# Staging the row operand of the high/low split through a PSUM bank in all three layers, with one dense-unit bank fewer and layer-0 splits spread over two quads

A Trainium2 kernel in raw Bass, reviewed for correctness before it was run.

## The reference

~~~python
import numpy as np
import jax
import jax.numpy as jnp
def _softmax(x, axis=-1):
    return jax.nn.softmax(x, axis=axis)
def _gelu(x):
    return jax.nn.gelu(x, approximate=True)
def _silu(x):
    return jax.nn.silu(x)
def _sigmoid(x):
    return jax.nn.sigmoid(x)
def _layernorm(x, axis=-1, eps=1e-05):
    m = jnp.mean(x, axis=axis, keepdims=True)
    v = jnp.var(x, axis=axis, keepdims=True)
    return (x - m) / jnp.sqrt(v + eps)
def _scatter_add(tgt, idx, src, axis=0):
    return tgt.at[idx].add(src)
def _segment_sum(src, seg, n):
    return jax.ops.segment_sum(src, seg, n)
kernel_name = 'mk_gnn_resnorm_d1_gnn_r8_fce729'
def setup_inputs(seed: int=0):
    np.random.seed(seed)
    _w = jnp.asarray
    def _rec_inputs():
        import jax
        import jax.numpy as jnp
        _gk = jax.random.key(seed)
        x = -8.776e-05 + 1 * jax.random.normal(jax.random.fold_in(_gk, 1), (6250, 512), jnp.float32)
        _s = jax.random.randint(jax.random.fold_in(_gk, 2), (50000,), 0, 6250, jnp.int32)
        _d = jax.random.randint(jax.random.fold_in(_gk, 3), (50000,), 0, 6250, jnp.int32)
        _loop = jnp.arange(6250, dtype=jnp.int32)
        src = jnp.concatenate([_s, _d, _loop])
        dst = jnp.concatenate([_d, _s, _loop])
        _o = jnp.argsort(dst, stable=True)
        src = src[_o]
        dst = dst[_o]
        return (x, src, dst)
    x, src, dst = _rec_inputs()
    def _L0_gnn_setup():
        import jax, jax.numpy as jnp
        import numpy as np
        N_NODES = 1250
        N_EDGES = 20000
        D_IN = 512
        D_HID = 512
        D_OUT = 512
        def _gcn_norm(edge_index, n_nodes):
            loop = jnp.arange(n_nodes, dtype=edge_index.dtype)
            src = jnp.concatenate([edge_index[0], loop])
            dst = jnp.concatenate([edge_index[1], loop])
            deg = jax.ops.segment_sum(jnp.ones_like(dst, dtype=jnp.float32), dst, num_segments=n_nodes)
            dinv = jnp.where(deg > 0, jax.lax.rsqrt(jnp.maximum(deg, 1.0)), 0.0)
            norm = dinv[src] * dinv[dst]
            return (src, dst, norm)
        def _gcn_conv(x, W, b, src, dst, norm, n_nodes):
            xw = x @ W
            msg = xw[src] * norm[:, None]
            out = jax.ops.segment_sum(msg, dst, num_segments=n_nodes)
            return out + b
        key = jax.random.key(seed)
        ks = jax.random.split(key, 8)
        x = jax.random.normal(ks[0], (N_NODES, D_IN), dtype=jnp.float32)
        edge_index = jax.random.randint(ks[1], (2, N_EDGES), 0, N_NODES, dtype=jnp.int64)
        def glorot(k, fan_in, fan_out):
            s = jnp.sqrt(6.0 / (fan_in + fan_out))
            return jax.random.uniform(k, (fan_in, fan_out), dtype=jnp.float32, minval=-s, maxval=s)
        W1 = glorot(ks[2], D_IN, D_HID)
        W2 = glorot(ks[3], D_HID, D_OUT)
        W3 = glorot(ks[4], D_OUT, D_OUT)
        b1 = jnp.zeros((D_HID,), jnp.float32)
        b2 = jnp.zeros((D_OUT,), jnp.float32)
        b3 = jnp.zeros((D_OUT,), jnp.float32)
        return {'x': x, 'edge_index': edge_index, 'W1': W1, 'b1': b1, 'W2': W2, 'b2': b2, 'W3': W3, 'b3': b3}
    _L0_gnn_all = _L0_gnn_setup()
    _L0_gnn_in = {k: v for k, v in _L0_gnn_all.items() if k in ('W1', 'b1', 'W2', 'b2', 'W3', 'b3')}
    del _L0_gnn_all
    return {'x': x, 'src': src, 'dst': dst, 'L0_gnn_W1': _L0_gnn_in['W1'], 'L0_gnn_b1': _L0_gnn_in['b1'], 'L0_gnn_W2': _L0_gnn_in['W2'], 'L0_gnn_b2': _L0_gnn_in['b2'], 'L0_gnn_W3': _L0_gnn_in['W3'], 'L0_gnn_b3': _L0_gnn_in['b3']}
def reference(x, src, dst, L0_gnn_W1, L0_gnn_b1, L0_gnn_W2, L0_gnn_b2, L0_gnn_W3, L0_gnn_b3):
    import jax
    import jax.numpy as jnp
    def _L0_gnn_ref(x, edge_index, W1, b1, W2, b2, W3, b3):
        import jax, jax.numpy as jnp
        import numpy as np
        N_NODES = 1250
        N_EDGES = 20000
        D_IN = 512
        D_HID = 512
        D_OUT = 512
        def _gcn_norm(edge_index, n_nodes):
            loop = jnp.arange(n_nodes, dtype=edge_index.dtype)
            src = jnp.concatenate([edge_index[0], loop])
            dst = jnp.concatenate([edge_index[1], loop])
            deg = jax.ops.segment_sum(jnp.ones_like(dst, dtype=jnp.float32), dst, num_segments=n_nodes)
            dinv = jnp.where(deg > 0, jax.lax.rsqrt(jnp.maximum(deg, 1.0)), 0.0)
            norm = dinv[src] * dinv[dst]
            return (src, dst, norm)
        def _gcn_conv(x, W, b, src, dst, norm, n_nodes):
            xw = x @ W
            msg = xw[src] * norm[:, None]
            out = jax.ops.segment_sum(msg, dst, num_segments=n_nodes)
            return out + b
        n = x.shape[0]
        src, dst, norm = _gcn_norm(edge_index, n)
        h = _gcn_conv(x, W1, b1, src, dst, norm, n)
        h = _gcn_conv(h, W2, b2, src, dst, norm, n)
        h = _gcn_conv(h, W3, b3, src, dst, norm, n)
        return h
    edge_index = jnp.stack([src, dst])
    x = _layernorm(x + _L0_gnn_ref(x, edge_index, L0_gnn_W1, L0_gnn_b1, L0_gnn_W2, L0_gnn_b2, L0_gnn_W3, L0_gnn_b3), axis=-1)
    return x
_drawn_inputs = setup_inputs
def setup_inputs(seed=0):
    import zlib
    import numpy as np
    out = dict(_drawn_inputs(seed))
    spreads = {'L0_gnn_b1': (0.0, 0.1), 'L0_gnn_b2': (0.0, 0.1), 'L0_gnn_b3': (0.0, 0.1)}
    factors = {}
    for name, (base, spread) in spreads.items():
        noise = np.random.default_rng([zlib.crc32(name.encode()), seed]).standard_normal(out[name].shape)
        drawn = base * np.exp(spread * noise) if base else spread * noise
        out[name] = jnp.asarray(drawn.astype(out[name].dtype))
    for name, factor in factors.items():
        out[name] = (out[name] * factor).astype(out[name].dtype)
    return out
~~~

## The kernel before

This version passed the check below.

Parts that the change does not touch are left out, as marked.

~~~python
from contextlib import ExitStack
import concourse.bass as bass
from concourse import mybir
F32 = mybir.dt.float32
I32 = mybir.dt.int32
F32R = mybir.dt.float32r
BF16 = mybir.dt.bfloat16
U8 = mybir.dt.uint8
ALU = mybir.AluOpType
ACT = mybir.ActivationFunctionType
AX = mybir.AxisListType
P = 128
EPS = 1e-5
LAYERS = 3
CPQ = 4
QUADS = 4
CPS = CPQ * QUADS
LPG = 8
CPW = 3
CPG = CPW * CPQ
OFFSET = 10
RING_QUADS = 5
RING_ORDER = (2, 3, 0, 1, 4)
FIRST_LINES = 2
LATE_TILES = 17
EARLY_STORES = 5
STORE_QUADS = 7
DENSE = 19
DENSE_SPARE = 700
EARLY_DENSE = 8
PAIR = 2
# ... lines 32 to 34 left out
BOUNDARY = 3
FIRST_SOURCE = 20
BLOCK = 4
YSLOTS = 8
ASLOTS = 5
WIDE_SLOTS = 5
WINDOW = 5
WIN_EDGES = 128
HALVES = 2
HOTS = 3
HOT_AHEAD = 2
BANKS = 2
WIDE = 32
SPARE = 8 * P
AHEAD = 8 * P
FIRST_SOURCE0 = 19
NEAR = 64
BITS = 6
LINE = 912
LOW = 16
COUNTS = 8
def gcn_three_layers_resnorm(nc, x, src, dst, W1, b1, W2, b2, W3, b3, out):
    N, D = x.shape
    E = src.shape[0]
    FB = D // P
    TILES = -(-N // P)
    LAST = N - (TILES - 1) * P
    LIST_STEPS = -(-E // (P * CPS))
    LIST_GROUPS = LIST_STEPS * CPS // LPG
    LIST_CHUNKS = LIST_STEPS * CPS
    ROW_BLOCKS = -(-LIST_CHUNKS // P)
    COLS = ROW_BLOCKS * P
    FULL_ROWS = E // P
    FULL_BLOCKS = FULL_ROWS // P
    TAIL_ROWS = FULL_ROWS - FULL_BLOCKS * P
    TAIL_EDGES = E - FULL_ROWS * P
    X_BATCH = 4
    LAST_WHOLE = LAST - LAST % 16
    LAST_PARTS = [(0, LAST_WHOLE), (LAST_WHOLE, LAST - LAST_WHOLE)]
    NEAR_PARTS = [(0, P - 16), (P - 16, 15)]
    X_BATCHES = (TILES - 1) // X_BATCH
    LN_STEPS = 6
    NORM_STEPS = 3
    LAST_WINDOW = 20
    RES_FROM = 2
    W_STEPS = 4 * FB + 4
    W_EARLY = 3 * FB + 2
    GPB = LIST_GROUPS // COUNTS
    CPB = GPB * LPG
    MIDS = 2 * P // LOW
    EDGES = E - N
    USED = -(-EDGES // P)
    GROUPS = -(-(USED - OFFSET) // CPG)
    CHUNKS = OFFSET + GROUPS * CPG
    def dense_groups(tiles):
        return ((P * (EDGES // N) * tiles - DENSE_SPARE) // P - OFFSET) // CPG
    DENSE_GROUPS, EARLY_GROUPS = dense_groups(DENSE), dense_groups(EARLY_DENSE)
# ... lines 92 to 95 left out
    DENSE_EDGES = group_chunk(DENSE_GROUPS) * P
    DENSE_CHUNKS = group_chunk(DENSE_GROUPS) + DENSE
    EARLY_CHUNKS = group_chunk(EARLY_GROUPS) + EARLY_DENSE
# ... lines 99 to 102 left out
    FIRST = [EARLY_GROUPS, DENSE_GROUPS, DENSE_GROUPS]
    GROUP = [(layer, own) for layer in range(LAYERS) for own in range(FIRST[layer], GROUPS)]
    QUAD = [(g, a) for g, (layer, own) in enumerate(GROUP) for a in range(CPW) if quad_chunks(own, a)]
    ALL_GROUPS = len(GROUP)
    ALL_QUADS = len(QUAD)
    GROUP_AT = [sum(layer < l for layer, own in GROUP) for l in range(LAYERS + 1)]
    QUAD_AT = [sum(GROUP[g][0] < l for g, a in QUAD) for l in range(LAYERS + 1)]
    QUADS_TO = [sum(h <= g for h, a in QUAD) for g in range(ALL_GROUPS)]
    LAYER_QUADS = [QUAD_AT[l + 1] - QUAD_AT[l] for l in range(LAYERS)]
    DENSE_QUADS = LAYER_QUADS[1]
    BLOCKS = (TILES - 1) // BLOCK + 1
    UNITS = BLOCKS * DENSE
    WPT = -(-P // (HALVES * WINDOW))
    WINDOWS = DENSE * WPT
    PARTS_PER_TILE = HALVES * WPT
    WIN_PARTS = HALVES * WINDOWS
    WIN_BLOCKS = -(-WIN_PARTS // P)
    LAST_NODES = P - WINDOW * (PARTS_PER_TILE - 1)
    TILE_SHIFT = 15
    TILE_FACTOR = (1 << TILE_SHIFT) // PARTS_PER_TILE + 1
    WIDTH = TILES * WINDOW
    HALF = WIDTH // 2
    IOTA = HALF + P
    HOT = WIDTH + WIDTH % 2
    HALF_AT = 256
    TILES_UP = 1 << (TILES - 1).bit_length()
    WIN_AT = 11
    WIN_PACE = 4
    EARLY_WINDOWS = EARLY_DENSE * WPT
    REST_AT = WIN_AT + EARLY_WINDOWS // WIN_PACE + 1
    REST_QUADS = LAYER_QUADS[0] - REST_AT - 6
# ... lines 134 to 137 left out
    UNITS_FROM = 2
    UNITS_TO = [0, DENSE_QUADS - 5, DENSE_QUADS - LAST_WINDOW]
    LAST_TO = DENSE_QUADS - 3
    RING = STORE_QUADS * CPQ
    LOOP_TILES = [TILES - 2, TILES - 1, TILES - 1]
    WINDOWS_USED = GROUPS * CPQ
    CONSTS = 7
    def block_of(b):
        return [0] if b == 0 else list(range(BLOCK * (b - 1) + 1, BLOCK * b + 1))
    def source(k):
        return (FIRST_SOURCE + k) % TILES
    def unit_quads(layer):
# ... lines 150 to 153 left out
    UNIT_QUAD = [unit_quads(layer) for layer in range(LAYERS)]
# ... lines 155 to 160 left out
    LOAD_QUAD = [load_quads(quads) for quads in UNIT_QUAD]
    SPLIT_QUAD = [[-1, 0, 0, 1, 1] + [q + 2 for q in quads[BLOCK + 1:]] for quads in LOAD_QUAD]
    BLOCK_OF = [b for b in range(BLOCKS) for _ in block_of(b)]
    LAST_GROUP = [min(GROUPS - 1, group_with((P * (EDGES // N) * (t + 1) + SPARE - 1) // P)) for t in range(TILES)]
    def source0(k):
        return (FIRST_SOURCE0 + k) % TILES
    def pair_of(b):
        return range(PAIR * b, min(PAIR * b + PAIR, TILES))
    UNIT0_QUAD = [UNITS0_FROM + (UNITS0_TO - UNITS0_FROM) * u // UNITS0 for u in range(UNITS0)]
    LOAD0_QUAD = [UNITS0_FROM - 4 if b < 2 else UNIT0_QUAD[(b - 1) * EARLY_DENSE - 1] + 1 for b in range(PAIRS0)]
    SPLIT0_QUAD = [UNITS0_FROM - 2 if b < 2 else LOAD0_QUAD[b] + 1 for b in range(PAIRS0)]
    LAST_UNIT0_QUAD = UNIT0_QUAD[-1]
    def units0_at(q):
        return [u for u in range(UNITS0) if UNIT0_QUAD[u] == q]
    def splits0_at(q):
        return [k for k in range(TILES) if SPLIT0_QUAD[k // PAIR] == q]
    def units_at(layer, q):
        return [u for u in range(UNITS) if UNIT_QUAD[layer][u] == q]
    def splits_at(layer, q):
        return [k for k in range(TILES) if SPLIT_QUAD[layer][k] == q]
    def first_quad(layer, own):
        return QUAD.index((GROUP.index((layer, own)), 0)) - QUAD_AT[layer]
    def finish_quads(layer):
        if layer > 0:
            sparse = [(first_quad(layer, LAST_GROUP[t] + 1), 0, t) for t in range(DENSE, LOOP_TILES[layer])]
            return sorted(sparse + [(UNIT_QUAD[layer][UNITS - DENSE + t] + 1, 1, t) for t in range(DENSE)])
        ready = sorted([(first_quad(0, LAST_GROUP[t] + 1) + 2, 0, t) for t in range(EARLY_DENSE, LOOP_TILES[0])]
                       + [(UNIT0_QUAD[UNITS0 - EARLY_DENSE + t] + 3, 1, t) for t in range(EARLY_DENSE)])
        found, at = [], -2
        for q, late, t in ready:
# ... lines 191 to 193 left out
    FINISH = [finish_quads(layer) for layer in range(LAYERS)]
    TURN_OF = [{t: k for k, (q, late, t) in enumerate(finish)} for finish in FINISH]
    def finished_at(layer, q):
        return [t for at, late, t in FINISH[layer] if at == q]
    def window_quad(w):
        if w < EARLY_WINDOWS:
            return WIN_AT + w // WIN_PACE
        return REST_AT + REST_QUADS * (w - EARLY_WINDOWS) // (WINDOWS - EARLY_WINDOWS)
    def window_bank(w):
        return DENSE_BANKS[w % 2] if w < EARLY_WINDOWS else BUILD_BANK
    def touch_quad(layer, t):
        g = max(FIRST[layer], -(-(P * (EDGES // N) * (t - 1) - AHEAD - 1 - P * OFFSET) // (P * CPG)))
        return first_quad(layer, g + 1) if g + 1 < GROUPS else LAYER_QUADS[layer]
    def resident(layer, k):
        return k == 0 or source(k) >= DENSE and SPLIT_QUAD[layer][k] < touch_quad(layer, source(k))
    def resident0(k):
        return source0(k) >= EARLY_DENSE and SPLIT0_QUAD[k // PAIR] < touch_quad(0, source0(k))
    def residual_split(t):
        k = (t - FIRST_SOURCE) % TILES
        return SPLIT_QUAD[LAYERS - 1][k] if resident(LAYERS - 1, k) else -2
    def residual_quads():
        due = {t: at for at, late, t in FINISH[LAYERS - 1]}
        left, found = set(range(TILES)), []
        for j in range(TILES):
            q = RES_FROM + j * (UNITS_TO[LAYERS - 1] - RES_FROM) // TILES
            t = min((t for t in left if residual_split(t) < q), key=lambda t: (t == TILES - 1, due.get(t, DENSE_QUADS), t))
# ... lines 220 to 222 left out
    RESIDUAL = residual_quads()
    assert RESIDUAL[-1][1] == TILES - 1 and all(q < at for q, t in RESIDUAL for at, late, u in FINISH[LAYERS - 1] if u == t)
    def residuals_at(q):
        return [j for j, (at, t) in enumerate(RESIDUAL) if at == q]
    def residuals_by(q):
        return sum(at < q for at, t in RESIDUAL)
    LOADED = [[k for k in range(TILES) if layer == 0 or not resident(layer, k)] for layer in range(LAYERS)]
    LOADED0 = [k for k in range(TILES) if not resident0(k)]
    def windows_at(q):
        return [w for w in range(WINDOWS) if window_quad(w) == q]
    LINE_CONSTS = 6
    SHARE = -(-E // P)
    SHARE += -SHARE % NEAR
    LAST_SHARE = E - (P - 1) * SHARE
    MOST_ENDS = (1 << BITS) - 1
    MOST_NEAR = LINE - SHARE - NEAR + 1
    LINE_BLOCKS = -(-USED // P)
    LAST_LINES = USED - (LINE_BLOCKS - 1) * P
    PAIRS = P // NEAR
    SRC_BITS = 13
    LOW_BITS = SRC_BITS + 7
    SPAN = CPG + 2
    PAIR_REACH = CPW * P + WIDE
    FAR = SHARE + PAIR_REACH - LINE
    LAST_CHUNKS = USED - group_chunk(GROUPS - 1)
    LAST_AT = group_chunk(GROUPS - 1)
    LAST_ROWS = LAST_CHUNKS * WIDE
    LAST_BASES = slice(WINDOWS_USED - CPQ, WINDOWS_USED)
# ... lines 251 to 257 left out
    assert LINE * P > EDGES
    assert (TILES - 1) % BLOCK == 0 and DENSE > 3 * BLOCK - 2 and YSLOTS == 2 * BLOCK and WIN_PARTS <= 512 and WIDTH <= HALF_AT
    assert HOT <= IOTA <= HALF_AT and 0 < LAST_NODES < WINDOW and 32 * WIN_BLOCKS <= P and DENSE <= 32
    assert all(r * TILE_FACTOR >> TILE_SHIFT == r // PARTS_PER_TILE for r in range(WIN_PARTS)) and P * WIN_BLOCKS * TILE_FACTOR < 1 << 24
    assert all(sorted(t for q, late, t in finish) == list(range(LOOP_TILES[layer])) for layer, finish in enumerate(FINISH))
    assert all(LAST_GROUP[t] + 1 < GROUPS for t in range(LOOP_TILES[LAYERS - 1])) and window_quad(WINDOWS - 1) < LAYER_QUADS[0] - 1
    assert FINISH[0][-1] == (LAYER_QUADS[0] - 2, 0, TILES - 3) and TURN_OF[0][TILES - 3] == TILES - 3
    assert all(q < LAYER_QUADS[layer] for layer in range(LAYERS) for q, late, t in FINISH[layer])
    assert all(abs(a[0] - b[0]) > 1 for a, b in zip(FINISH[0], FINISH[0][1:])) and len(pair_of(0)) == PAIR and Y0_SLOTS == 2 * PAIR
    assert all(len(windows_at(q)) <= WIDE0_SLOTS for q in UNIT0_QUAD) and REST_AT + 2 < UNITS0_FROM and (TILES - 1) % PAIR == 0
    assert all(SPLIT0_QUAD[b] < UNIT0_QUAD[b * EARLY_DENSE] for b in range(PAIRS0))
    assert 0 < EARLY_GROUPS and group_chunk(EARLY_GROUPS + BOUNDARY) >= EARLY_DENSE * (EDGES // N + 1) + BOUNDARY * CPW
    assert FAR > 0 and (P - 2) * SHARE + SHARE + PAIR_REACH <= E and LAST_SHARE < LINE
    lines_dram = nc.dram_tensor("lines_dram", [P * LINE, 1], I32, kind="Internal").ap()
    a_dram = nc.dram_tensor("a_dram", [DENSE * P, TILES * P], U8, kind="Internal").ap()
    y_dram = [nc.dram_tensor(f"y{l}_dram", [TILES * P, D], F32, kind="Internal").ap() for l in range(LAYERS)]
    with ExitStack() as ctx:
        def sb(name, shape, dt):
            return ctx.enter_context(nc.sbuf_tensor(name, shape, dt))
        def sem(name):
            return ctx.enter_context(nc.semaphore(name))
# ... lines 279 to 308 left out
        with ExitStack() as shared:
            def first(name, shape, dt):
                return shared.enter_context(nc.sbuf_tensor(name, shape, dt))
# ... lines 312 to 384 left out
        EARLY_QUADS = 3
# ... lines 386 to 446 left out
        BEFORE_TILES = -(-P * WIN_BLOCKS // PARTS_PER_TILE)
# ... lines 448 to 463 left out
        dst_off = w23[:, 3, 0:CPS]
        ps = ctx.enter_context(nc.psum_tensor("ps", [P, 8, 512], F32))
        ORDER_BANK, TURN_BANK, PRODUCT_BANK, DEG_BANK = 4, 4, 5, 7
        LAST_TURN_BANK, LAST_PRODUCT_BANK = 6, 2
        LIST_BANK, OWNER_BANK, HIGH_BANK = 2, 7, 0
        X_BANK, BIAS_BANK, IOTA_BANK = 4, 5, 7
        GROUP_BANK, PLACE_BANK = 4, 2
        SLOT_AT, FIRST_AT = 3 * P, 3 * P
        BUILD_BANK, DENSE_BANKS = 5, (3, 6)
        UNIT_BANKS = (3, 6, 4)
        TURN_BANKS = (BUILD_BANK, 6)
        iota_ps = ps[:, IOTA_BANK, 2 * P:3 * P]
        turned = ps[:, :, :].rearrange("p b n -> p (b n)")
        consts_ready = sem("consts_ready")
        iota_spread = sem("iota_spread")
        bias_spread = sem("bias_spread")
        x_spread = sem("x_spread")
        pads_ready = sem("pads_ready")
        line_consts = sem("line_consts")
# ... lines 483 to 564 left out
        win_columns = sem("win_columns")
        win_hot = sem("win_hot")
        win_built = sem("win_built")
        win_kept = sem("win_kept")
        a_stored = [sem(f"a_stored{k}") for k in range(2)]
        a_loaded = [sem(f"a_loaded{k}") for k in range(ASLOTS)]
        a_ready = sem("a_ready")
        y_loaded = [sem(f"y_loaded{k}") for k in range(YSLOTS)]
        high_ready = sem("high_ready")
        split_ready = sem("split_ready")
        dense_done = sem("dense_done")
        dense_added = sem("dense_added")
        b3_loaded = sem("b3_loaded")
        first_ready = sem("first_ready")
        first_spread = sem("first_spread")
        mask0_ready = sem("mask0_ready")
        a0_loaded = [sem(f"a0_loaded{k}") for k in range(A0_SLOTS)]
        a0_ready = sem("a0_ready")
        y0_loaded = [sem(f"y0_loaded{k}") for k in range(Y0_SLOTS)]
        high0_ready = sem("high0_ready")
        split0_ready = sem("split0_ready")
        dense0_done = sem("dense0_done")
        dense0_added = sem("dense0_added")
        any_places = sem("any_places")
        any_counted = sem("any_counted")
        any_staged = sem("any_staged")
        any_gathered = sem("any_gathered")
        any_off = sem("any_off")
        any_hot = sem("any_hot")
        any_summed = sem("any_summed")
# ... lines 595 to 612 left out
        def chunks_of(n):
            g, a = QUAD[n]
            return quad_chunks(own_of(g), a)
        def loads_of(k, layer, tile):
            return sum((TILES * (m - 1) + j) % YSLOTS == k for m in range(1, layer + 1) for j in LOADED[m] if m < layer or j <= tile)
        def loads0_of(slot, k):
            return sum(j % Y0_SLOTS == slot for j in LOADED0 if j <= k)
        def units_before(layer, b):
            return (layer - 1) * UNITS + b * DENSE
        def slot_users(layer, tile):
            return units_before(layer, BLOCK_OF[tile - YSLOTS] + 1) if tile >= YSLOTS else units_before(layer, 0)
        def units0_before(k):
# ... lines 625 to 633 left out
        def parts_done(tiles):
            return 16 * (tiles + (len(LAST_PARTS) - 1 if tiles == TILES else 0))
        def tile_of(t):
            return acc[:, bass.ds(D * t, D)]
        @block.sync
        def _(sp):
# ... lines 640 to 705 left out
            def load_y0(k):
# ... lines 707 to 709 left out
                if units0_before(k) > 0:
                    sp.wait_ge(dense0_done, units0_before(k))
                sp.dma_start(y0_raw[k % Y0_SLOTS], node_rows(y_dram[0], source0(k), 0, P)).then_inc(y0_loaded[k % Y0_SLOTS], 16)
            def load_a0(u):
                b, t = divmod(u, EARLY_DENSE)
                if u == 0:
                    for k in range(2):
                        sp.wait_ge(a_stored[k], 16 * ((EARLY_DENSE + 1 - k) // 2))
                if u >= A0_SLOTS:
                    sp.wait_ge(a0_ready, u - A0_SLOTS + 1)
                width = P * len(pair_of(b))
                sp.dma_start(a0_slots[u % A0_SLOTS][:, 0:width],
                             a_dram[P * t:P * (t + 1), P * source0(PAIR * b):P * source0(PAIR * b) + width]).then_inc(a0_loaded[u % A0_SLOTS], 16)
            def load_dense0(q):
                for b in range(PAIRS0):
# ... lines 725 to 739 left out
            def load_a(layer, u):
# ... lines 741 to 745 left out
                sp.dma_start(a_slots[n % ASLOTS][:, 0:width],
                             a_dram[P * t:P * (t + 1), first:first + width]).then_inc(a_loaded[n % ASLOTS], 16)
            def load_y(layer, tile):
                n = TILES * (layer - 1) + tile
                if slot_users(layer, tile) > 0:
                    sp.wait_ge(dense_done, slot_users(layer, tile))
                sp.dma_start(y_rows[n % YSLOTS][:, 1, :], node_rows(y_dram[layer], source(tile), 0, P)).then_inc(y_loaded[n % YSLOTS], 16)
            def load_x(j):
                t = RESIDUAL[j][1]
# ... lines 755 to 761 left out
            def store_rows(layer, t):
                k = TURN_OF[layer][t]
                if layer < LAYERS - 1:
                    sp.wait_ge(y_ready, layer * TILES + k + 1)
                    sp.dma_start(node_rows(y_dram[layer + 1], t, 0, P), tile_of(t)).then_inc(y_stored, 16)
                else:
                    sp.wait_ge(o_ready, k + 1)
                    sp.dma_start(node_rows(out, t, 0, P), tile_of(t)).then_inc(o_stored, 16)
            def first_layer():
                for q in range(LAYER_QUADS[0]):
# ... lines 772 to 809 left out
            def last_tile(layer):
# ... lines 811 to 815 left out
                else:
                    sp.wait_ge(o_ready, t + 1)
                    for a, rows in parts_of(t):
                        sp.dma_start(node_rows(out, t, a, rows), tile_of(t)[a:a + rows, :]).then_inc(o_stored, 16)
            with order_holds(sp):
                for k in range(EARLY_STORES):
# ... lines 822 to 944 left out
        def _(pe):
# ... lines 946 to 1090 left out
            def turn_done_tile(t):
                turn = TURN_OF[0].get(t, t)
                if t < EARLY_DENSE:
                    pe.wait_ge(dense0_added, UNITS0 - EARLY_DENSE + t + 1)
                    pe.wait_ge(added, 2 * BOUNDARY)
                else:
# ... lines 1097 to 1123 left out
            def sum_starts():
                pe.wait_ge(win_masks, 1)
                pe.wait_ge(w_copied, W_STEPS)
                for b in range(WIN_BLOCKS):
                    pe.matmul(ps[:, BUILD_BANK, 32 * b:32 * b + DENSE], before_win[:, P * b:P * (b + 1)], deg[:, 0, 0:DENSE],
                              start=True, stop=True)
                pe.matmul(ps[:, BUILD_BANK, P:P + DENSE], ones[:, :], deg[:, 0, 0:DENSE], start=True, stop=True).then_inc(win_summed, 1)
            def turn_windows(k):
                rows = (v_win, lo_win)[k]
                pe.wait_ge(win_values, 1)
                for b in range(WIN_BLOCKS):
                    width = min(P, WIN_PARTS - P * b)
                    mm = pe.transpose(ps[:, TURN_BANKS[k], P * b:P * b + width], rows[0:width, b, :], ident[0:width, 0:width])
                mm.then_inc(win_turned, 1)
            def build_window(w):
                pe.wait_ge(win_hot, w + 1)
                if w > EARLY_WINDOWS:
                    pe.wait_ge(win_kept, w)
                elif w > 1:
                    pe.wait_ge(win_kept, w - 1)
                for h in range(HALVES):
                    mm = pe.matmul(ps[:, window_bank(w), HALF_AT * h:HALF_AT * h + WIDTH], lo_hot[:, w % HOTS, h, :],
                                   v_hot[:, w % HOTS, h, 0:WIDTH], start=True, stop=True)
                mm.then_inc(win_built, 1)
            def build(q):
                if q == 3:
# ... lines 1150 to 1154 left out
            def dense0_unit(u):
                b, t = divmod(u, EARLY_DENSE)
                bank = DENSE_BANKS[u % 2]
                tiles = pair_of(b)
                if u == 0:
                    pe.wait_ge(win_kept, EARLY_WINDOWS)
                if t == 0:
                    pe.wait_ge(split0_ready, tiles[-1] + 1)
                pe.wait_ge(a0_ready, u + 1)
                if u >= 2:
# ... lines 1165 to 1170 left out
            def dense_unit(layer, u):
# ... lines 1172 to 1174 left out
                if t == 0:
                    pe.wait_ge(split_ready, TILES * (layer - 1) + block_of(b)[-1] + 1)
                pe.wait_ge(a_ready, n + 1)
                if n >= len(UNIT_BANKS):
                    pe.wait_ge(dense_added, n - len(UNIT_BANKS) + 1)
                tiles = block_of(b)
                for k, tile in enumerate(tiles):
# ... lines 1182 to 1196 left out
            def first_layer():
                for q in range(LAYER_QUADS[0]):
                    g, a = QUAD[q]
                    windows, units = windows_at(q), units0_at(q)
                    late = q >= LAYER_QUADS[0] - 2
                    if q == LAYER_QUADS[0] - 1:
                        place_group(g - 1)
                        multiply_part(TURN_BANK, turned_sb, range(FB // 2, FB))
                        sum_quad(q)
                        turn_done_tile(TILES - 2)
                        continue
                    sum_quad(q)
                    if late:
                        pe.wait_ge(turn_copied, TILES - 2)
                        pe.wait_ge(h_ready, TILES - 3)
                        multiply_part(TURN_BANK, turned_sb, range(0, FB // 2))
                    for w in windows[:1]:
                        build_window(w)
                    if a == 0 and q > 0:
                        place_group(g - 1)
                    if not units:
                        for w in windows[1:2]:
                            build_window(w)
                    for t in finished_at(0, q + 1):
                        turn_done_tile(t)
                    if not late:
                        for t in finished_at(0, q):
                            multiply_tile(TURN_OF[0][t], TURN_BANK)
                    build(q)
                    for u in units[:1]:
                        dense0_unit(u)
                    for w in windows[1 if units else 2:]:
                        build_window(w)
                    for u in units[1:]:
                        dense0_unit(u)
            def last_tile(layer):
                if layer > 0:
                    place_group(GROUP_AT[layer + 1] - 1)
                    return
                place_group(GROUP_AT[1] - 1)
                pe.wait_ge(turn_copied, TILES - 1)
                multiply_part(TURN_BANK, turned_sb, range(0, FB // 2))
                pe.wait_ge(added, 2 * GROUP_AT[1])
                pe.wait_ge(dense0_added, UNITS0)
                for k in range(FB):
                    mm = pe.transpose(ps[:, LAST_TURN_BANK, k * P:(k + 1) * P], tile_of(TILES - 1)[:, k * P:(k + 1) * P], ident[:, :])
                mm.then_inc(tile_turned, 1)
                multiply_part(TURN_BANK, turned_sb, range(FB // 2, FB))
# ... lines 1245 to 1289 left out
        def _(act):
            act.wait_ge(consts_ready, CONSTS)
            act.copy(iota_ps, place_iota[:, :]).then_inc(iota_spread, 1)
            act.wait_ge(edges_turned, 1)
            act.copy(dst_f, turned[:, 0:COLS]).then_inc(dst_ready, 1)
            dests = ([wT[:, k, :] for k in range(FB)] + [w23[:, k, :] for k in range(FB)]
                     + [b_cols[:, l, :] for l in range(2)] + [bias[:, l, :] for l in range(2)]
                     + [wT[:, k, :] for k in range(FB)] + [w123[:, k, :] for k in range(FB)])
            def copy_weights(a, b):
                for k in range(a, b):
                    act.wait_ge(w_step, k + 1)
                    act.copy(dests[k], ps[:, 5 + k % 2, :]).then_inc(w_copied, 1)
            copy_weights(0, FB)
            act.wait_ge(deg_counted, COUNTS)
# ... lines 1304 to 1306 left out
            act.wait_ge(counts_back, 1)
            act.copy(counts_turned, ps[0:LIST_GROUPS, GROUP_BANK, 256:512]).then_inc(counts_ready, 1)
            def root():
                act.wait_ge(deg_ready, 1)
                act.activation(deg[:, 1, :], deg[:, 0, :], ACT.Sqrt).then_inc(sqrt_done, 1)
            def scale_x(t):
                act.activation(tile_of(t), tile_of(t), ACT.Copy, scale=dinv[:, t:t + 1]).then_inc(y0_scaled, 1)
            def stage_rows(t):
                if not is_static(t, 0):
                    act.wait_ge(tile_turned, t)
                act.activation(row_sb[:, :], tile_of(t), ACT.Copy).then_inc(tile_staged, 1)
            def keep_turned(t):
                act.wait_ge(tile_turned, t + 1)
# ... lines 1320 to 1322 left out
            def scale_rows(layer, t, h=h_sb, turn=None):
                act.wait_ge(h_ready, (layer * TILES + 1) + (t if turn is None else turn))
                act.activation(tile_of(t), h[:, :], ACT.Copy, scale=dinv[:, bass.ds(t, 1)]).then_inc(y_ready, 1)
            def spread_bias(layer):
                if layer > 0:
                    if layer == LAYERS - 1:
                        act.wait_ge(b3_loaded, 16)
                    act.copy(ps[:, BIAS_BANK, :], bias[:, layer, :]).then_inc(bias_spread, 1)
            def spread_x(t):
                act.wait_ge(x_loaded, parts_done(TILES) if is_static(t, TILES - 1) else 16 * t + 16)
                if not is_static(t, 0):
                    act.wait_ge(ln_step, LN_STEPS * t + (2 - LN_STEPS))
                act.copy(ps[:, X_BANK, :], x_sb).then_inc(x_spread, 1)
            def std(t):
                act.wait_ge(ln_step, LN_STEPS * t + 5)
# ... lines 1338 to 1352 left out
            def copy_slots(g):
                rows = LAST_ROWS if own_of(g) == GROUPS - 1 else P
                act.wait_ge(summed, QUADS_TO[g])
                if g >= 1:
                    act.wait_ge(placed, g)
                act.copy(slots_high[0:rows, :], ps[0:rows, g % BANKS, :]).then_inc(slots_copied, 1)
            def keep_windows(windows):
                for w in windows:
# ... lines 1361 to 1367 left out
                    if k < WPT - 1:
                        act.copy(a_rows[:, :, node:node + HALVES * WINDOW].rearrange("p s (h n) -> p h s n", h=HALVES), counted
                                 ).then_inc(win_kept, 1)
                    else:
                        act.copy(a_rows[:, :, node:node + WINDOW], counted[:, 0, :, :])
                        act.copy(a_rows[:, :, node + WINDOW:P], counted[:, 1, :, 0:LAST_NODES]).then_inc(win_kept, 1)
            def high_part(layer, tile):
                n = TILES * (layer - 1) + tile
                if tile in LOADED[layer]:
                    act.wait_ge(y_loaded[n % YSLOTS], 16 * loads_of(n % YSLOTS, layer, tile))
                if slot_users(layer, tile) > 0:
                    act.wait_ge(dense_done, slot_users(layer, tile))
                act.copy(y_parts[n % YSLOTS][:, 0, :],
                         y_rows[n % YSLOTS][:, 1, :] if tile in LOADED[layer] else tile_of(source(tile))).then_inc(high_ready, 1)
            def high0(k):
                if k in LOADED0:
                    act.wait_ge(y0_loaded[k % Y0_SLOTS], 16 * loads0_of(k % Y0_SLOTS, k))
                if units0_before(k) > 0:
                    act.wait_ge(dense0_done, units0_before(k))
                act.copy(y0_high[k % Y0_SLOTS], y0_raw[k % Y0_SLOTS] if k in LOADED0 else tile_of(source0(k))).then_inc(high0_ready, 1)
            def widen_a0(u):
                width = P * len(pair_of(u // EARLY_DENSE))
                act.wait_ge(a0_loaded[u % A0_SLOTS], 16 * (u // A0_SLOTS + 1))
                if u >= WIDE0_SLOTS:
                    act.wait_ge(dense0_done, u - WIDE0_SLOTS + 1)
                act.copy(wide0[:, u % WIDE0_SLOTS, 0:width], a0_slots[u % A0_SLOTS][:, 0:width]).then_inc(a0_ready, 1)
            def widen_a(layer, u):
                n = units_before(layer, 0) + u
                width = P * len(block_of(u // DENSE))
                act.wait_ge(a_loaded[n % ASLOTS], 16 * (n // ASLOTS + 1))
                if n >= WIDE_SLOTS:
                    act.wait_ge(dense_done, n - WIDE_SLOTS + 1)
                act.copy(wide_slots[n % WIDE_SLOTS][:, 0:width], a_slots[n % ASLOTS][:, 0:width]).then_inc(a_ready, 1)
            def dense_layer(layer):
                if layer == 1:
# ... lines 1403 to 1462 left out
            with order_holds(act):
                root()
                act.wait_ge(dinv_ready, 1)
                act.wait_ge(x_all_loaded, 16 * (1 + len(LAST_PARTS)))
                for k in range((TILES - LATE_TILES) // X_BATCH):
                    for r in range(X_BATCH):
# ... lines 1469 to 1478 left out
            with act.Else():
                copy_weights(FB, W_STEPS)
                root()
                act.wait_ge(dinv_ready, 1)
                act.wait_ge(x_all_loaded, 16 * (1 + len(LAST_PARTS)))
                for t in range(TILES):
                    scale_x(t)
# ... lines 1486 to 1489 left out
        def _(dve):
# ... lines 1491 to 1502 left out
            dve.wait_ge(line_consts, LINE_CONSTS)
            dve.wait_ge(near_loaded, 16 * (3 * len(NEAR_PARTS) + 2))
            mark(dve.tensor_copy(share[:, 0:1], near_dst[:, 0:1]))
            mark(dve.tensor_tensor(share[:, 1:2], own_share[:, :], near_dst[:, 0:1], ALU.subtract))
# ... lines 1507 to 1640 left out
            def scale_late():
                dve.wait_ge(x_all_loaded, 16 * (1 + len(LAST_PARTS)))
                for t in range(TILES - LATE_TILES, TILES):
                    dve.tensor_scalar(tile_of(t), tile_of(t), dinv[:, t:t + 1], None, ALU.mult).then_inc(y0_scaled_late, 1)
            def split_lines(blocks):
                columns = slice(P * blocks.start, P * blocks.stop)
# ... lines 1647 to 1790 left out
            def add_residual(j, groups, units):
                t = RESIDUAL[j][1]
                buf = x_bufs[j % 2]
                if j == 0:
                    dve.wait_ge(y_stored, 16 * TILES * (LAYERS - 1))
                dve.wait_ge(x_turn_loaded[j % 2], 16 * (j // 2) + 16 * (len(LAST_PARTS) if t == TILES - 1 else 1))
                dve.tensor_tensor(buf, buf, ps[:, BIAS_BANK, :], ALU.add).then_inc(x_biased, 1)
                dve.wait_ge(added, 2 * groups)
                dve.wait_ge(dense_added, units)
                dve.wait_ge(split_ready, TILES * (LAYERS - 2) + residual_splits(j))
                dve.wait_ge(x_biased, j + 1)
                dve.scalar_tensor_tensor(out=tile_of(t), in0=buf, scalar=inv_sum[:, t:t + 1], in1=tile_of(t),
# ... lines 1803 to 1806 left out
            def begin_norm(k, t):
                at, done = 12 * (k % 2), NORM_STEPS * k
                if k > 1:
                    dve.wait_ge(o_ready, k - 1)
                dve.bn_stats(ln[:, at:at + 6], tile_of(t)).then_inc(norm_step, 1)
                dve.wait_ge(norm_step, done + 1)
                dve.bn_aggr(ln[:, at + 6:at + 8], ln[:, at:at + 6]).then_inc(norm_step, 1)
# ... lines 1814 to 1900 left out
                if q == WIN_AT - 3:
                    value_windows()
                if q in (WIN_AT - 2, WIN_AT - 1):
                    keep_columns(q - (WIN_AT - 2))
                for w in windows_at(q + 1)[:HOT_AHEAD]:
                    stage_window(w)
            def low_part(layer, tile):
                n = TILES * (layer - 1) + tile
                dve.wait_ge(high_ready, n + 1)
                dve.tensor_tensor(y_parts[n % YSLOTS][:, 1, :], y_rows[n % YSLOTS][:, 1, :] if tile in LOADED[layer] else tile_of(source(tile)),
                                  y_parts[n % YSLOTS][:, 0, :].bitcast(F32), ALU.subtract).then_inc(split_ready, 1)
            def low0(k):
                dve.wait_ge(high0_ready, k + 1)
                dve.tensor_tensor(y0_low[k % Y0_SLOTS], y0_raw[k % Y0_SLOTS] if k in LOADED0 else tile_of(source0(k)),
                                  y0_high[k % Y0_SLOTS].bitcast(F32),
                                  ALU.subtract).then_inc(split0_ready, 1)
            def add0_unit(u, groups):
                dve.wait_ge(dense0_done, u + 1)
                if groups > 0:
                    dve.wait_ge(added, 2 * groups)
                if u > 0:
                    dve.wait_ge(dense0_added, u)
                rows = tile_of(u % EARLY_DENSE)
                dve.scalar_tensor_tensor(out=rows, in0=ps[:, DENSE_BANKS[u % 2], :], scalar=0.5, in1=rows,
                                         op0=ALU.mult, op1=ALU.add).then_inc(dense0_added, 1)
# ... lines 1926 to 2019 left out
            def add_any(layer, i, t):
# ... lines 2021 to 2029 left out
                dve.wait_ge(any_added, n + (before + 1))
                dve.tensor_tensor(tile_of(t), tile_of(t), ps[:, 0, :], ALU.add).then_inc(any_added, 1)
            linked = count[0]
            with order_holds(dve):
# ... lines 2034 to 2083 left out
_INS = ["x", "src", "dst", "L0_gnn_W1", "L0_gnn_b1", "L0_gnn_W2", "L0_gnn_b2", "L0_gnn_W3", "L0_gnn_b3"]
def kernel(**inputs):
# ... lines 2086 to 2090 left out
    for name in _INS:
        a = np.ascontiguousarray(inputs[name])
        arrays[f"in_{name}_dram"] = a
        aps.append(nc.dram_tensor(f"in_{name}_dram", a.shape, mybir.dt.from_np(a.dtype), kind="ExternalInput").ap())
    out = nc.dram_tensor("out_0_dram", inputs["x"].shape, F32, kind="ExternalOutput").ap()
# ... lines 2096 to 2099 left out
~~~

## The change

The low half of each source tile is a VectorE `tensor_tensor` with two SBUF inputs, which competes with GpSimd for the shared read interface. ScalarE, which already reads the rows for the high half, now also copies them into a PSUM bank, so that the subtraction takes one input from PSUM. Layers 1 and 2 use bank 4, given up by `UNIT_BANKS`. Layer 0 borrows `BUILD_BANK` between window builds and moves the second tile of each pair after the first two one quad later, so that each staged quad has a single split.

~~~diff
--- before.py
+++ after.py
@@ -167,18 +167,26 @@
     def pair_of(b):
         return range(PAIR * b, min(PAIR * b + PAIR, TILES))
     UNIT0_QUAD = [UNITS0_FROM + (UNITS0_TO - UNITS0_FROM) * u // UNITS0 for u in range(UNITS0)]
     LOAD0_QUAD = [UNITS0_FROM - 4 if b < 2 else UNIT0_QUAD[(b - 1) * EARLY_DENSE - 1] + 1 for b in range(PAIRS0)]
-    SPLIT0_QUAD = [UNITS0_FROM - 2 if b < 2 else LOAD0_QUAD[b] + 1 for b in range(PAIRS0)]
+    SPLIT0_QUAD = [UNITS0_FROM - 2 if k < 2 * PAIR else LOAD0_QUAD[k // PAIR] + 1 + k % PAIR for k in range(TILES)]
     LAST_UNIT0_QUAD = UNIT0_QUAD[-1]
     def units0_at(q):
         return [u for u in range(UNITS0) if UNIT0_QUAD[u] == q]
     def splits0_at(q):
-        return [k for k in range(TILES) if SPLIT0_QUAD[k // PAIR] == q]
+        return [k for k in range(TILES) if SPLIT0_QUAD[k] == q]
     def units_at(layer, q):
         return [u for u in range(UNITS) if UNIT_QUAD[layer][u] == q]
     def splits_at(layer, q):
         return [k for k in range(TILES) if SPLIT_QUAD[layer][k] == q]
+    def staged(layer, k):
+        return len(splits_at(layer, SPLIT_QUAD[layer][k])) == 1 and SPLIT_QUAD[layer][k] >= 0
+    def staged_before(layer, tile):
+        return sum(staged(m, k) for m in range(1, layer + 1) for k in range(TILES) if m < layer or k < tile)
+    def staged0(k):
+        return k >= 2 * PAIR and len(splits0_at(SPLIT0_QUAD[k])) == 1
+    def splits0_by(q):
+        return sum(at <= q for at in SPLIT0_QUAD)
     def first_quad(layer, own):
         return QUAD.index((GROUP.index((layer, own)), 0)) - QUAD_AT[layer]
     def finish_quads(layer):
         if layer > 0:
@@ -206,9 +214,9 @@
         return first_quad(layer, g + 1) if g + 1 < GROUPS else LAYER_QUADS[layer]
     def resident(layer, k):
         return k == 0 or source(k) >= DENSE and SPLIT_QUAD[layer][k] < touch_quad(layer, source(k))
     def resident0(k):
-        return source0(k) >= EARLY_DENSE and SPLIT0_QUAD[k // PAIR] < touch_quad(0, source0(k))
+        return source0(k) >= EARLY_DENSE and SPLIT0_QUAD[k] < touch_quad(0, source0(k))
     def residual_split(t):
         k = (t - FIRST_SOURCE) % TILES
         return SPLIT_QUAD[LAYERS - 1][k] if resident(LAYERS - 1, k) else -2
     def residual_quads():
@@ -264,9 +272,10 @@
     assert FINISH[0][-1] == (LAYER_QUADS[0] - 2, 0, TILES - 3) and TURN_OF[0][TILES - 3] == TILES - 3
     assert all(q < LAYER_QUADS[layer] for layer in range(LAYERS) for q, late, t in FINISH[layer])
     assert all(abs(a[0] - b[0]) > 1 for a, b in zip(FINISH[0], FINISH[0][1:])) and len(pair_of(0)) == PAIR and Y0_SLOTS == 2 * PAIR
     assert all(len(windows_at(q)) <= WIDE0_SLOTS for q in UNIT0_QUAD) and REST_AT + 2 < UNITS0_FROM and (TILES - 1) % PAIR == 0
-    assert all(SPLIT0_QUAD[b] < UNIT0_QUAD[b * EARLY_DENSE] for b in range(PAIRS0))
+    assert all(SPLIT0_QUAD[k] < UNIT0_QUAD[k // PAIR * EARLY_DENSE] for k in range(TILES))
+    assert all(len(units0_at(SPLIT0_QUAD[k])) in (1, 2, 3) for k in range(TILES) if staged0(k))
     assert 0 < EARLY_GROUPS and group_chunk(EARLY_GROUPS + BOUNDARY) >= EARLY_DENSE * (EDGES // N + 1) + BOUNDARY * CPW
     assert FAR > 0 and (P - 2) * SHARE + SHARE + PAIR_REACH <= E and LAST_SHARE < LINE
     lines_dram = nc.dram_tensor("lines_dram", [P * LINE, 1], I32, kind="Internal").ap()
     a_dram = nc.dram_tensor("a_dram", [DENSE * P, TILES * P], U8, kind="Internal").ap()
@@ -469,9 +478,9 @@
         X_BANK, BIAS_BANK, IOTA_BANK = 4, 5, 7
         GROUP_BANK, PLACE_BANK = 4, 2
         SLOT_AT, FIRST_AT = 3 * P, 3 * P
         BUILD_BANK, DENSE_BANKS = 5, (3, 6)
-        UNIT_BANKS = (3, 6, 4)
+        UNIT_BANKS, STAGE_BANK = (3, 6), 4
         TURN_BANKS = (BUILD_BANK, 6)
         iota_ps = ps[:, IOTA_BANK, 2 * P:3 * P]
         turned = ps[:, :, :].rearrange("p b n -> p (b n)")
         consts_ready = sem("consts_ready")
@@ -570,8 +579,9 @@
         a_loaded = [sem(f"a_loaded{k}") for k in range(ASLOTS)]
         a_ready = sem("a_ready")
         y_loaded = [sem(f"y_loaded{k}") for k in range(YSLOTS)]
         high_ready = sem("high_ready")
+        y_staged = sem("y_staged")
         split_ready = sem("split_ready")
         dense_done = sem("dense_done")
         dense_added = sem("dense_added")
         b3_loaded = sem("b3_loaded")
@@ -581,8 +591,9 @@
         a0_loaded = [sem(f"a0_loaded{k}") for k in range(A0_SLOTS)]
         a0_ready = sem("a0_ready")
         y0_loaded = [sem(f"y0_loaded{k}") for k in range(Y0_SLOTS)]
         high0_ready = sem("high0_ready")
+        y0_staged = sem("y0_staged")
         split0_ready = sem("split0_ready")
         dense0_done = sem("dense0_done")
         dense0_added = sem("dense0_added")
         any_places = sem("any_places")
@@ -1134,10 +1145,12 @@
                 for b in range(WIN_BLOCKS):
                     width = min(P, WIN_PARTS - P * b)
                     mm = pe.transpose(ps[:, TURN_BANKS[k], P * b:P * b + width], rows[0:width, b, :], ident[0:width, 0:width])
                 mm.then_inc(win_turned, 1)
-            def build_window(w):
+            def build_window(w, splits=0):
                 pe.wait_ge(win_hot, w + 1)
+                if w >= EARLY_WINDOWS and splits > 0:
+                    pe.wait_ge(split0_ready, splits)
                 if w > EARLY_WINDOWS:
                     pe.wait_ge(win_kept, w)
                 elif w > 1:
                     pe.wait_ge(win_kept, w - 1)
@@ -1210,14 +1223,14 @@
                         pe.wait_ge(turn_copied, TILES - 2)
                         pe.wait_ge(h_ready, TILES - 3)
                         multiply_part(TURN_BANK, turned_sb, range(0, FB // 2))
                     for w in windows[:1]:
-                        build_window(w)
+                        build_window(w, splits0_by(q - 1))
                     if a == 0 and q > 0:
                         place_group(g - 1)
                     if not units:
                         for w in windows[1:2]:
-                            build_window(w)
+                            build_window(w, splits0_by(q - 1))
                     for t in finished_at(0, q + 1):
                         turn_done_tile(t)
                     if not late:
                         for t in finished_at(0, q):
@@ -1225,9 +1238,9 @@
                     build(q)
                     for u in units[:1]:
                         dense0_unit(u)
                     for w in windows[1 if units else 2:]:
-                        build_window(w)
+                        build_window(w, splits0_by(q))
                     for u in units[1:]:
                         dense0_unit(u)
             def last_tile(layer):
                 if layer > 0:
@@ -1376,16 +1389,23 @@
                 if tile in LOADED[layer]:
                     act.wait_ge(y_loaded[n % YSLOTS], 16 * loads_of(n % YSLOTS, layer, tile))
                 if slot_users(layer, tile) > 0:
                     act.wait_ge(dense_done, slot_users(layer, tile))
-                act.copy(y_parts[n % YSLOTS][:, 0, :],
-                         y_rows[n % YSLOTS][:, 1, :] if tile in LOADED[layer] else tile_of(source(tile))).then_inc(high_ready, 1)
+                rows = y_rows[n % YSLOTS][:, 1, :] if tile in LOADED[layer] else tile_of(source(tile))
+                act.copy(y_parts[n % YSLOTS][:, 0, :], rows).then_inc(high_ready, 1)
+                if staged(layer, tile):
+                    act.wait_ge(split_ready, n)
+                    act.copy(ps[:, STAGE_BANK, :], rows).then_inc(y_staged, 1)
             def high0(k):
                 if k in LOADED0:
                     act.wait_ge(y0_loaded[k % Y0_SLOTS], 16 * loads0_of(k % Y0_SLOTS, k))
                 if units0_before(k) > 0:
                     act.wait_ge(dense0_done, units0_before(k))
-                act.copy(y0_high[k % Y0_SLOTS], y0_raw[k % Y0_SLOTS] if k in LOADED0 else tile_of(source0(k))).then_inc(high0_ready, 1)
+                rows = y0_raw[k % Y0_SLOTS] if k in LOADED0 else tile_of(source0(k))
+                act.copy(y0_high[k % Y0_SLOTS], rows).then_inc(high0_ready, 1)
+                if staged0(k):
+                    act.wait_ge(split0_ready, k)
+                    act.copy(ps[:, BUILD_BANK, :], rows).then_inc(y0_staged, 1)
             def widen_a0(u):
                 width = P * len(pair_of(u // EARLY_DENSE))
                 act.wait_ge(a0_loaded[u % A0_SLOTS], 16 * (u // A0_SLOTS + 1))
                 if u >= WIDE0_SLOTS:
@@ -1906,13 +1926,21 @@
                     stage_window(w)
             def low_part(layer, tile):
                 n = TILES * (layer - 1) + tile
                 dve.wait_ge(high_ready, n + 1)
-                dve.tensor_tensor(y_parts[n % YSLOTS][:, 1, :], y_rows[n % YSLOTS][:, 1, :] if tile in LOADED[layer] else tile_of(source(tile)),
+                rows = y_rows[n % YSLOTS][:, 1, :] if tile in LOADED[layer] else tile_of(source(tile))
+                if staged(layer, tile):
+                    dve.wait_ge(y_staged, staged_before(layer, tile) + 1)
+                    rows = ps[:, STAGE_BANK, :]
+                dve.tensor_tensor(y_parts[n % YSLOTS][:, 1, :], rows,
                                   y_parts[n % YSLOTS][:, 0, :].bitcast(F32), ALU.subtract).then_inc(split_ready, 1)
             def low0(k):
                 dve.wait_ge(high0_ready, k + 1)
-                dve.tensor_tensor(y0_low[k % Y0_SLOTS], y0_raw[k % Y0_SLOTS] if k in LOADED0 else tile_of(source0(k)),
+                rows = y0_raw[k % Y0_SLOTS] if k in LOADED0 else tile_of(source0(k))
+                if staged0(k):
+                    dve.wait_ge(y0_staged, sum(staged0(j) for j in range(k + 1)))
+                    rows = ps[:, BUILD_BANK, :]
+                dve.tensor_tensor(y0_low[k % Y0_SLOTS], rows,
                                   y0_high[k % Y0_SLOTS].bitcast(F32),
                                   ALU.subtract).then_inc(split0_ready, 1)
             def add0_unit(u, groups):
                 dve.wait_ge(dense0_done, u + 1)
~~~

## The check

The check is the build for the chip, then a run in the instruction-level simulator with its race detector on. The run must end, and the outputs must be finite and agree with the reference within bounds. The ways it can end:

A. it passes
B. a data race: two accesses to the same memory (SBUF, PSUM or DRAM) that nothing orders, a PSUM bank conflict among them
C. a semaphore race: a wait that different increments can meet, or an increment or clear that is not ordered with a wait and can change what the wait sees
D. deadlock or hang: instructions wait on each other for ever, whether the build finds the cycle, the simulator stops, or the run times out
E. NaN or inf turns up in an output or on the way
F. wrong values: finite, but they differ from the reference by more than the check allows
G. a read of memory that was never written or still holds another tile's data, or an access out of bounds
H. the build refuses the kernel: no space, an operand or instruction that the hardware rules do not allow, or a check of the builder such as low-precision accumulation
I. the chip stops the program with an error

## The review, before the run

**Bank 5 in layer 0 (riskiest).** From `REST_AT` on it now has four users. PE writes windows, ACT reads them in `keep_windows`, ACT writes staged rows, and DVE reads those rows in `low0`.
- Stage to DVE is ordered by `dve.wait_ge(y0_staged, ...)`. The count is the number of staged tiles up to and including k, which matches ACT's order.
- DVE to the next stage is ordered by `act.wait_ge(split0_ready, k)`, meaning all k earlier splits are done.
- DVE to the next window is ordered by the new wait in `build_window`.
- Window to stage has no explicit wait. It rests on ACT keeping the first window of quad q before `high0` of q, and any second window after it.

PE mirrors that order. `windows[:1]` waits for `splits0_by(q - 1)`, and `windows[1 if units else 2:]` waits for `splits0_by(q)`. The new assertion forces a staged quad to contain units, so the cut falls after the first window.

The ACT and DVE loops over layer-0 quads are left out. If ACT staged before keeping the first window, PE and ACT would conflict on bank 5. If ACT kept both windows first, PE would wait for `split0_ready` for ever. The same would follow if DVE added `units[1]` before `low0`. This place deserves the least trust.

**Numbers there.** TILES is 49. With three quads per full group and one in the last group, layer 0 has 166 quads. There are 247 windows, of which 104 are early and never use bank 5. The other 143 fall in quads 38 to 159, one or two per quad. The `splits0_by(q)` case therefore arises only in two-window quads that contain units, 16 of the 21.

`stage_window` runs one quad ahead with three hot slots. It needs at most the first window of the current quad, which does not wait for that quad's split, so no cycle appears there.

**WAR on ACT.** The stage write follows ACT's own read of bank 5 in `keep_windows`, with only program order between them. In-order execution should cover this. A detector that wants a semaphore between same-engine accesses would object.

**Bank 4 in layers 1 and 2.**
- Under `order_holds`, the shown code has no other user once `UNIT_BANKS` is `(3, 6)`.
- The last layer-0 products in bank 4 are read by DVE before `h_ready`, which ACT waits for in `scale_rows`. The first staged tile comes later.
- `act.wait_ge(split_ready, n)` covers the previous read, and `staged_before + 1` matches the increments across both layers.
- Tiles 0 to 4 sit at quads -1, 0, 0, 1, 1 and are never staged. A staged tile is alone in its quad, so ACT only waits for DVE work of earlier quads.

**Two unit banks instead of three.** The PE wait uses `len(UNIT_BANKS)`, so n >= 2 waits for `dense_added >= n - 1`. Layer 2 has 247 units, 209 of them in 99 quads, up to three per quad. The third must wait for the first to be added. This hangs only if DVE waits, before that add, on a PE result issued after the third unit. Layer 0 already runs on two banks, but the later loops are hidden.

**Row buffers.** ACT now reads `rows` twice. If `y_rows` and `y_parts` share slot 1, the in-place write is still safe, because DVE waits for `y_staged` first. DMA reuse of a slot waits for `dense_done` or `dense0_done`. PE reaches those counts only after the split is ready, so the second read is covered. Resident tiles are touched later by DVE, after the same wait.

**Schedule.** `SPLIT0_QUAD` is now per tile. The visible index uses and `resident0` follow, and the assertion keeps each split before its pair's first unit.

**Operands and numerics.** The copy is fp32 to fp32 in PSUM, a full 512-column bank. The Trainium skill's PSUM page allows VectorE one tensor input from PSUM, and there is exactly one. The values subtracted are unchanged. No SBUF is added, and there are two new semaphores.

The PE waits match a consistent ACT order, and every visible edge closes.

A 58%, B 14%, C 2%, D 18%, E 1%, F 2%, G 1%, H 3%, I 1%

Forecast: A

## The result

The version failed with a data race.

~~~text
RaceCondition: Single-core race (core 0)
WRITE(ps) without proper synchronization with prior op READ(ps) which is Activation instruction #236, but this WRITE is only synchronized with Activation instructions through #232.
Prior Instruction I-20174 : ACT TensorCopy wait:S[win_built]>=117 out=[dt.uint8@ring_set+41080:[[57344, 128], [128, 49], [1, 5]]] in=[dt.float32@ps_set+2560:[[4096, 128], [1, 245]]] 
Current Instruction I-20179 : ACT TensorCopy wait:S[split0_ready]>=4 out=[dt.float32@ps_set+2560:[[4096, 128], [1, 512]]] in=[dt.float32@acc_set+11776:[[25600, 128], [1, 512]]]  update:S[y0_staged]++1
~~~

## The repair

A later version passed the same check. Against the failing version:

~~~diff
--- before.py
+++ after.py
@@ -1397,19 +1397,21 @@
                     act.copy(ps[:, STAGE_BANK, :], rows).then_inc(y_staged, 1)
             def high0(k):
                 if k in LOADED0:
                     act.wait_ge(y0_loaded[k % Y0_SLOTS], 16 * loads0_of(k % Y0_SLOTS, k))
                 if units0_before(k) > 0:
                     act.wait_ge(dense0_done, units0_before(k))
                 rows = y0_raw[k % Y0_SLOTS] if k in LOADED0 else tile_of(source0(k))
                 act.copy(y0_high[k % Y0_SLOTS], rows).then_inc(high0_ready, 1)
                 if staged0(k):
+                    q = SPLIT0_QUAD[k]
                     act.wait_ge(split0_ready, k)
+                    act.wait_ge(win_kept, sum(window_quad(w) < q for w in range(WINDOWS)) + len(windows_at(q)[:1]))
                     act.copy(ps[:, BUILD_BANK, :], rows).then_inc(y0_staged, 1)
             def widen_a0(u):
                 width = P * len(pair_of(u // EARLY_DENSE))
                 act.wait_ge(a0_loaded[u % A0_SLOTS], 16 * (u // A0_SLOTS + 1))
                 if u >= WIDE0_SLOTS:
                     act.wait_ge(dense0_done, u - WIDE0_SLOTS + 1)
                 act.copy(wide0[:, u % WIDE0_SLOTS, 0:width], a0_slots[u % A0_SLOTS][:, 0:width]).then_inc(a0_ready, 1)
             def widen_a(layer, u):
                 n = units_before(layer, 0) + u
~~~

## Why

**The two accesses.** `ps_set+2560` is 5 × 512 fp32, the start of bank 5, which is `BUILD_BANK`.

The prior read is an ACT copy that waits for `win_built` >= 117. It reads 245 contiguous columns, and `WIDTH` is 49 × 5 = 245. `WPT` is 13 and 117 = 9 × 13, so this is window 116, the last window of its tile. The copy is the first of the two in the `else` branch: `act.copy(a_rows[:, :, node:node + WINDOW], counted[:, 0, :, :])`. The second copy of that branch carries the `win_kept` increment. Window 116 lies past the 104 early windows, so it was built in bank 5.

The current write waits for `split0_ready` >= 4 and increments `y0_staged`, so it is the stage copy for k = 4, the first tile that `staged0` admits. Its source `acc_set+11776` is 23 × 512, tile 23, and `source0(4)` is 19 + 4 = 23.

**What is missing.** The change makes ACT write a bank that ACT itself reads in `keep_windows`. Ahead of that write stand the waits of `high0` and the new `act.wait_ge(split0_ready, k)`. The latter shows that DVE finished splits 0 to 3. It says nothing of ACT's own read of window 116. Program order is all that orders the two, and the detector does not accept that within ACT.

Before the change, bank 5 was refilled with windows by PE, behind `pe.wait_ge(win_kept, w)`. That wait covers PE's next window and gives ACT no knowledge of its own latest read. It does help one window later: PE builds window 116 only after `win_kept` >= 116, so ACT's wait for `win_built` >= 117 covers the reads through window 115. This fits a covered point (#232) just short of the read (#236). Which instruction #232 is cannot be told from the message.

**The repair.** The cure is the added line `act.wait_ge(win_kept, sum(window_quad(w) < q for w in range(WINDOWS)) + len(windows_at(q)[:1]))`. It makes ACT wait for all windows of earlier quads and the first window of quad q. For a tile's last window, `win_kept` comes from the second copy, after the first on the same in-order engine, and the run accepted this as covering both. `q = SPLIT0_QUAD[k]` only feeds the count.

The `[:1]` matters. A second window of quad q is built by PE after `splits0_by(q)`, which includes the split this stage feeds. Waiting for that window here would therefore hang (not run).

The line adds a real completion edge on ACT, so it does more than rename the access. The shown repair leaves the rest of the change alone: two-entry `UNIT_BANKS`, `STAGE_BANK`, the per-tile `SPLIT0_QUAD`, the PE waits in `build_window`, and the DVE reads of the staged banks. With them unchanged the later version passed, so they are not the fault.

**Not settled.** The value of `SPLIT0_QUAD[4]`, and whether window 116 belongs to that quad or an earlier one, depend on constants left out. The message shows one conflict, at the first staged tile, so it does not tell whether later staged tiles would have been reported in the failing version. They share the same missing wait.

## On a chip

Nothing shown measures an ACT write overtaking an earlier ACT read of the same PSUM bytes, so harm on a chip is possible but not established; if it happened, window counts copied into `a_rows` would be wrong. The Trainium skill's PSUM page calls the ScalarE queue strict FIFO, and at least two more ACT copies follow the read in code order before the stage write, which speaks against it. The skill's VectorE page shows that program order alone does not protect a same-engine read after a write, but says nothing of this write after a read.

## The review in hindsight

The review found the exact pair and dismissed it: "The stage write follows ACT's own read of bank 5 in `keep_windows`, with only program order between them. In-order execution should cover this." It even added that "A detector that wants a semaphore between same-engine accesses would object", then forecast A with B at 14%.

The unchecked assumption was that this check counts program order on one engine as synchronisation. The kernel itself suggested otherwise. DVE waits for its own increments in `dve.wait_ge(x_biased, j + 1)`, `dve.wait_ge(norm_step, done + 1)` and `dve.wait_ge(dense0_added, u)`. Those waits guard DVE reads after DVE writes, not a write after a read, but they would be useless if program order on one engine were always enough. Against that habit, the new ACT write waited for nothing that ACT's latest bank-5 read signals: `win_kept` is awaited by PE in `build_window`, but by no line of `high0`.

The least trust went to the cross-engine order of window, stage and split in the hidden loops, with 18% on a hang. The later version passed with those lines unchanged, so that order held in this check. The missing edge was already written down in the review as "Window to stage has no explicit wait".

## What to carry to other kernels

When a change lets an engine write a PSUM bank that the same engine already reads, look for a semaphore wait that covers the last read; this race detector does not take program order on ACT as one. A semaphore that one engine increments for another's benefit, like `win_kept` here for PE, orders the owner's own next write only if the owner waits for it or learns of it through a chain of waits. Where a kernel already has an engine wait for its own increments, a new same-engine reuse on ACT or DVE with no such wait, no explicit drain and no chain of waits through other engines deserves a forecast of a race. Count the wait only up to what precedes it in that engine's order.
